# Raw two-layer GNN kernel: per-block duplicate merging, indirect gather and accumulating scatter, node MLP and two layer norms, hand-written semaphores

A Trainium2 kernel in raw Bass, reviewed for correctness before it was run.

## The reference

~~~python
import numpy as np
import jax
import jax.numpy as jnp
def _softmax(x, axis=-1):
    return jax.nn.softmax(x, axis=axis)
def _gelu(x):
    return jax.nn.gelu(x, approximate=True)
def _silu(x):
    return jax.nn.silu(x)
def _sigmoid(x):
    return jax.nn.sigmoid(x)
def _layernorm(x, axis=-1, eps=1e-05):
    m = jnp.mean(x, axis=axis, keepdims=True)
    v = jnp.var(x, axis=axis, keepdims=True)
    return (x - m) / jnp.sqrt(v + eps)
def _scatter_add(tgt, idx, src, axis=0):
    return tgt.at[idx].add(src)
def _segment_sum(src, seg, n):
    return jax.ops.segment_sum(src, seg, n)
kernel_name = 'mk_gnn_resnorm_d2_gnn_r32_a20d9f'
def setup_inputs(seed: int=0):
    np.random.seed(seed)
    _w = jnp.asarray
    def _rec_inputs():
        import jax
        import jax.numpy as jnp
        _gk = jax.random.key(seed)
        x = -0.0001006 + 1 * jax.random.normal(jax.random.fold_in(_gk, 1), (50000, 96), jnp.float32)
        src = jax.random.randint(jax.random.fold_in(_gk, 2), (50000,), 0, 50000, jnp.int32)
        dst = jnp.minimum((50000 * jax.random.uniform(jax.random.fold_in(_gk, 3), (50000,)) ** 2.0).astype(jnp.int32), 49999)
        _o = jnp.argsort(dst, stable=True)
        src = src[_o]
        dst = dst[_o]
        edge_attr_96 = 5.93493e-05 + 1.00006 * jax.random.normal(jax.random.fold_in(_gk, 11), (50000, 96), jnp.float32)
        edge_weight = jax.random.uniform(jax.random.fold_in(_gk, 13), (50000,), jnp.float32, 0.0, 0.999998)
        return (x, src, dst, edge_attr_96, edge_weight)
    x, src, dst, edge_attr_96, edge_weight = _rec_inputs()
    def _L0_gnn_setup():
        import jax, jax.numpy as jnp
        import numpy as np
        N_NODES = 50000
        N_EDGES = 25000
        NIN = 96
        NOUT = 96
        key = jax.random.key(seed)
        ks = jax.random.split(key, 10)
        s = 1.0 / np.sqrt(NIN)
        so = 1.0 / np.sqrt(NOUT)
        return {'x': jax.random.normal(ks[0], (N_NODES, NIN), dtype=jnp.float32), 'edge_index': jax.random.randint(ks[1], (2, N_EDGES), 0, N_NODES, dtype=jnp.int64), 'edge_attr': jax.random.normal(ks[2], (N_EDGES, NIN), dtype=jnp.float32), 'W_edge': jax.random.uniform(ks[3], (NIN, NIN), jnp.float32, -s, s), 'b_edge': jax.random.uniform(ks[4], (NIN,), jnp.float32, -s, s), 'eps': jnp.zeros((), dtype=jnp.float32), 'W1': jax.random.uniform(ks[5], (NOUT, NIN), jnp.float32, -s, s), 'b1': jax.random.uniform(ks[6], (NOUT,), jnp.float32, -s, s), 'W2': jax.random.uniform(ks[7], (NOUT, NOUT), jnp.float32, -so, so), 'b2': jax.random.uniform(ks[8], (NOUT,), jnp.float32, -so, so)}
    _L0_gnn_all = _L0_gnn_setup()
    _L0_gnn_in = {k: v for k, v in _L0_gnn_all.items() if k in ('W_edge', 'b_edge', 'eps', 'W1', 'b1', 'W2', 'b2')}
    del _L0_gnn_all
    def _L1_gnn_setup():
        import jax, jax.numpy as jnp
        import numpy as np
        N_NODES = 50000
        N_EDGES = 25000
        D_FEAT = 96
        key = jax.random.key(seed)
        k1, k2, k3 = jax.random.split(key, 3)
        X = jax.random.normal(k1, (N_NODES, D_FEAT), dtype=jnp.float32)
        edge_index = jax.random.randint(k2, (2, N_EDGES), 0, N_NODES, dtype=jnp.int64)
        edge_weight = jax.random.uniform(k3, (N_EDGES,), dtype=jnp.float32)
        return {'X': X, 'edge_index': edge_index, 'edge_weight': edge_weight}
    _L1_gnn_all = _L1_gnn_setup()
    _L1_gnn_in = {k: v for k, v in _L1_gnn_all.items() if k in ()}
    del _L1_gnn_all
    return {'x': x, 'src': src, 'dst': dst, 'edge_attr_96': edge_attr_96, 'edge_weight': edge_weight, 'L0_gnn_W_edge': _L0_gnn_in['W_edge'], 'L0_gnn_b_edge': _L0_gnn_in['b_edge'], 'L0_gnn_eps': _L0_gnn_in['eps'], 'L0_gnn_W1': _L0_gnn_in['W1'], 'L0_gnn_b1': _L0_gnn_in['b1'], 'L0_gnn_W2': _L0_gnn_in['W2'], 'L0_gnn_b2': _L0_gnn_in['b2']}
def reference(x, src, dst, edge_attr_96, edge_weight, L0_gnn_W_edge, L0_gnn_b_edge, L0_gnn_eps, L0_gnn_W1, L0_gnn_b1, L0_gnn_W2, L0_gnn_b2):
    import jax
    import jax.numpy as jnp
    def _L0_gnn_ref(x, edge_index, edge_attr, W_edge, b_edge, eps, W1, b1, W2, b2):
        import jax, jax.numpy as jnp
        import numpy as np
        N_NODES = 50000
        N_EDGES = 25000
        NIN = 96
        NOUT = 96
        ea = edge_attr @ W_edge.T + b_edge
        src, dst = (edge_index[0], edge_index[1])
        msg = jax.nn.relu(x[src] + ea)
        aggr = jax.ops.segment_sum(msg, dst, num_segments=N_NODES)
        h = (1.0 + eps) * x + aggr
        h = jax.nn.relu(h @ W1.T + b1)
        return h @ W2.T + b2
    def _L1_gnn_ref(X, edge_index, edge_weight):
        import jax, jax.numpy as jnp
        import numpy as np
        N_NODES = 50000
        N_EDGES = 25000
        D_FEAT = 96
        dst, src = (edge_index[0], edge_index[1])
        messages = edge_weight[:, None] * X[src]
        out = jax.ops.segment_sum(messages, dst, num_segments=X.shape[0])
        return out
    edge_index = jnp.stack([src, dst])
    x = _layernorm(x + _L0_gnn_ref(x, edge_index, edge_attr_96, L0_gnn_W_edge, L0_gnn_b_edge, L0_gnn_eps, L0_gnn_W1, L0_gnn_b1, L0_gnn_W2, L0_gnn_b2), axis=-1)
    x = _layernorm(x + _L1_gnn_ref(x, edge_index, edge_weight), axis=-1)
    return x
_drawn_inputs = setup_inputs
def setup_inputs(seed=0):
    import zlib
    import numpy as np
    out = dict(_drawn_inputs(seed))
    spreads = {}
    factors = {'L0_gnn_b_edge': 3.245}
    for name, (base, spread) in spreads.items():
        noise = np.random.default_rng([zlib.crc32(name.encode()), seed]).standard_normal(out[name].shape)
        drawn = base * np.exp(spread * noise) if base else spread * noise
        out[name] = jnp.asarray(drawn.astype(out[name].dtype))
    for name, factor in factors.items():
        out[name] = (out[name] * factor).astype(out[name].dtype)
    return out
~~~

## The kernel

A first version; none has passed the check yet.

The kernel runs both message-passing layers over blocks of 640 edges or nodes, in two slots, with one hand-synchronised program per engine. In each block a comparison matrix merges messages with equal destinations onto the last one. The other lanes are sent to private spare rows, so the accumulating scatter never repeats a row. Between the two scatters the node phase applies the MLP, the residual and the layer norm, and seeds `agg1` with the result. A skewed loop order lets the gather and match of one block overlap the sums and scatter of the block before.

~~~python
import concourse.bass as bass
from concourse import mybir
from contextlib import ExitStack
def gnn_kernel(nc, x, src, dst, edge_attr, edge_weight, w_edge_t, b_edge, eps, w1_t, b1, w2_t, b2, out):
    fp32 = mybir.dt.float32
    i32 = mybir.dt.int32
    ALU = mybir.AluOpType
    ACT = mybir.ActivationFunctionType
    AX = mybir.AxisListType
    N, D = x.shape
    E = src.shape[0]
    assert N == E
    P = 128
    G = 5
    BLK = G * P
    NB = N // BLK
    TAIL = N - NB * BLK
    PAIRS = NB // 2
    assert NB % 2 == 0 and 0 < TAIL <= P
    SPARE = BLK
    LN_EPS = 1e-5
    BANK = 512
    def full(a, width):
        return a[0:NB * BLK, :].rearrange("(b p g) d -> b p (g d)", p=P, g=G)
    def last(a):
        return a[NB * BLK:N, :]
    col = lambda a: a.rearrange("(n o) -> n o", o=1)
    src_c, dst_c, w_c = col(src), col(dst), col(edge_weight)
    agg0 = nc.dram_tensor("agg0", [N + SPARE, D], fp32, kind="Internal").ap()
    h_all = nc.dram_tensor("h_all", [N, D], fp32, kind="Internal").ap()
    agg1 = nc.dram_tensor("agg1", [N + SPARE, D], fp32, kind="Internal").ap()
    ctx = ExitStack()
    with ctx:
        def sb(name, shape, dt=fp32):
            return ctx.enter_context(nc.sbuf_tensor(name, shape, dt))
        def pb(name, shape):
            return ctx.enter_context(nc.psum_tensor(name, shape, fp32))
        def sem(name):
            return ctx.enter_context(nc.semaphore(name))
        ident = sb("ident", [P, P])
        after = sb("after", [P, BLK])
        spare_f = sb("spare_f", [P, G])
        spare_i = sb("spare_i", [P, G], i32)
        we = sb("we", [D + 1, D])
        w1 = sb("w1", [D, D])
        w2 = sb("w2", [D + 1, D])
        b1c = sb("b1c", [D, 1])
        eps1 = sb("eps1", [P, 1])
        lneps = sb("lneps", [P, 1])
        zeros = sb("zeros", [P, 4800])
        key_col = sb("key_col", [P, 2, G], i32)
        key_row = sb("key_row", [P, 2, BLK], i32)
        get_col = sb("get_col", [P, 2, G], i32)
        wgt = sb("wgt", [P, 2, G])
        attr = sb("attr", [P, 2, G * D])
        attr_t = [sb(f"attr_t{s}", [D + 1, BLK]) for s in range(2)]
        got = sb("got", [P, 2, G * D])
        pre = sb("pre", [P, 2, G * D])
        msg = sb("msg", [P, 2, G * D])
        same = sb("same", [P, 2, G * BLK])
        count = sb("count", [P, 2, G])
        is_last = sb("is_last", [P, 2, G])
        off_spare = sb("off_spare", [P, 2, G])
        off_last = sb("off_last", [P, 2, G])
        put_col = sb("put_col", [P, 2, G], i32)
        sums = sb("sums", [P, 2, G * D])
        xin = sb("xin", [P, 2, G * D])
        ain = sb("ain", [P, 2, G * D])
        hin = sb("hin", [P, 2, G * D])
        h_t = sb("h_t", [D, BLK])
        hid_t = sb("hid_t", [D + 1, BLK])
        y = sb("y", [P, G * D])
        sq = sb("sq", [P, G * D])
        tot = sb("tot", [P, G])
        mean = sb("mean", [P, G])
        var = sb("var", [P, G])
        std = sb("std", [P, G])
        rstd = sb("rstd", [P, G])
        res = sb("res", [P, 2, G * D])
        wide = [pb(f"wide{s}", [P, 2 * BANK]) for s in range(2)]
        mid = [pb(f"mid{s}", [P, BANK]) for s in range(2)]
        tot_ps = [pb(f"tot_ps{s}", [P, BANK]) for s in range(2)]
        s_pool_go = sem("s_pool_go")
        s_sp_go = sem("s_sp_go")
        s_wts = sem("s_wts")
        s_const = sem("s_const")
        s_iota = sem("s_iota")
        s_spare = sem("s_spare")
        s_eps = sem("s_eps")
        s_zero = sem("s_zero")
        s_cleared = sem("s_cleared")
        s_ones = sem("s_ones")
        class Edge:
            def __init__(self, tag):
                self.key_in = [sem(f"{tag}_key_in{s}") for s in range(2)]
                self.get_in = [sem(f"{tag}_get_in{s}") for s in range(2)]
                self.load_in = [sem(f"{tag}_load_in{s}") for s in range(2)]
                self.got_in = [sem(f"{tag}_got_in{s}") for s in range(2)]
                self.put_done = [sem(f"{tag}_put_done{s}") for s in range(2)]
                self.matched = sem(f"{tag}_matched")
                self.dve = sem(f"{tag}_dve")
                self.put_ready = sem(f"{tag}_put_ready")
                self.attr_tp = sem(f"{tag}_attr_tp")
                self.attr_ts = sem(f"{tag}_attr_ts")
                self.ea_mm = sem(f"{tag}_ea_mm")
                self.added = sem(f"{tag}_added")
                self.msg_ready = sem(f"{tag}_msg_ready")
                self.sum_mm = sem(f"{tag}_sum_mm")
                self.sums_ready = sem(f"{tag}_sums_ready")
        class Node:
            def __init__(self, tag):
                self.x_in = [sem(f"{tag}_x_in{s}") for s in range(2)]
                self.stored = [sem(f"{tag}_stored{s}") for s in range(2)]
                self.h = sem(f"{tag}_h")
                self.tp = sem(f"{tag}_tp")
                self.ts = sem(f"{tag}_ts")
                self.hid_mm = sem(f"{tag}_hid_mm")
                self.hid = sem(f"{tag}_hid")
                self.out_mm = sem(f"{tag}_out_mm")
                self.y = sem(f"{tag}_y")
                self.tot = sem(f"{tag}_tot")
                self.mean = sem(f"{tag}_mean")
                self.cent = sem(f"{tag}_cent")
                self.sq = sem(f"{tag}_sq")
                self.var = sem(f"{tag}_var")
                self.std = sem(f"{tag}_std")
                self.rstd = sem(f"{tag}_rstd")
                self.res = sem(f"{tag}_res")
        e0, e1 = Edge("e0"), Edge("e1")
        n0, n1 = Node("n0"), Node("n1")
        def had(i, s, back):
            return not isinstance(i, int) or 2 * i + s >= back
        def skewed(eng, lead, follow):
            lead(0, 0, G, P)
            def pair(i):
                lead(i, 1, G, P)
                follow(i, 0, G, P)
                lead(i + 1, 0, G, P)
                follow(i, 1, G, P)
            pair(0)
            with eng.Fori(1, PAIRS - 1) as i:
                pair(i)
            lead(PAIRS - 1, 1, G, P)
            follow(PAIRS - 1, 0, G, P)
            lead(PAIRS, 0, 1, TAIL)
            follow(PAIRS - 1, 1, G, P)
            follow(PAIRS, 0, 1, TAIL)
        def straight(eng, step):
            step(0, 0, G, P)
            step(0, 1, G, P)
            with eng.Fori(1, PAIRS) as i:
                step(i, 0, G, P)
                step(i, 1, G, P)
            step(PAIRS, 0, 1, TAIL)
        def dram(a, i, s, tiles):
            return full(a, None)[2 * i + s, :, :] if tiles == G else last(a)
        def row_of(a, i, s, tiles):
            flat = a.rearrange("(o n) -> o n", o=1)
            if tiles == G:
                r = a[0:NB * BLK].rearrange("(b o n) -> b o n", o=1, n=BLK)[2 * i + s, :, :]
                return r.to_broadcast([P, BLK])
            return flat[:, NB * BLK:N].to_broadcast([TAIL, TAIL])
        def slot_total(i, n, tiles, m=None):
            return 16 * n * (i + 1) if tiles == G else 16 * n * i + 16 * (n if m is None else m)
        CW = 4800
        chunks = []
        at, total = 0, (N + SPARE) * D
        flat0 = agg0.rearrange("n d -> (n d)")
        while at < total:
            w = min(CW, (total - at) // P)
            chunks.append((at, w))
            at += P * w
        assert at == total
        CLEARS = len(chunks) + 1
        block = ctx.enter_context(nc.Block())
        @block.sync
        def _(sp):
            sp.dma_start(we[0:D, :], w_edge_t).then_inc(s_wts, 16)
            sp.dma_start(we[D:D + 1, :], b_edge).then_inc(s_wts, 16)
            sp.dma_start(w1[:, :], w1_t).then_inc(s_wts, 16)
            sp.dma_start(w2[0:D, :], w2_t).then_inc(s_wts, 16)
            sp.dma_start(w2[D:D + 1, :], b2).then_inc(s_wts, 16)
            sp.dma_start(b1c[:, :], b1).then_inc(s_wts, 16)
            sp.dma_start(eps1[:, :], eps.to_broadcast([P, 1])).then_inc(s_wts, 16)
            def load_edges(e, key_1d, get_1d, key, get, i, s, tiles, rows):
                w = tiles
                if had(i, s, 2):
                    used = 16 * G * i
                    done = 2 * i + s - 1
                    sp.wait_ge(e.put_ready, done)
                    if e is e0:
                        sp.wait_ge(e.attr_tp, done)
                    else:
                        sp.wait_ge(e.msg_ready, done)
                    sp.sem_inc(s_sp_go, 1)
                    sp.wait_ge(e.got_in[s], used)
                sp.dma_start(get_col[0:rows, s, 0:w], dram(get, i, s, tiles)).then_inc(e.get_in[s], 16)
                sp.dma_start(key_col[0:rows, s, 0:w], dram(key, i, s, tiles)).then_inc(e.key_in[s], 16)
                sp.dma_start(key_row[0:rows, s, 0:tiles * rows],
                             row_of(key_1d, i, s, tiles)).then_inc(e.key_in[s], 16)
                if e is e0:
                    sp.dma_start(attr[0:rows, s, 0:w * D],
                                 dram(edge_attr, i, s, tiles)).then_inc(e.load_in[s], 16)
                else:
                    sp.dma_start(wgt[0:rows, s, 0:w], dram(w_c, i, s, tiles)).then_inc(e.load_in[s], 16)
            straight(sp, lambda *b: load_edges(e0, dst, src, dst_c, src_c, *b))
            sp.wait_ge(e0.put_done[1], 16 * G * PAIRS)
            sp.wait_ge(e0.put_done[0], 16 * G * PAIRS + 16)
            def load_nodes(i, s, tiles, rows):
                if had(i, s, 2):
                    sp.wait_ge(n0.y, 2 * i + s - 1)
                sp.dma_start(xin[0:rows, s, 0:tiles * D], dram(x, i, s, tiles)).then_inc(n0.x_in[s], 16)
                sp.dma_start(ain[0:rows, s, 0:tiles * D], dram(agg0[0:N, :], i, s, tiles)).then_inc(n0.x_in[s], 16)
            straight(sp, load_nodes)
            straight(sp, lambda *b: load_edges(e1, src, dst, src_c, dst_c, *b))
            sp.wait_ge(e1.put_done[1], 16 * G * PAIRS)
            sp.wait_ge(e1.put_done[0], 16 * G * PAIRS + 16)
            def load_final(i, s, tiles, rows):
                if had(i, s, 2):
                    sp.wait_ge(n1.cent, 2 * i + s - 1)
                sp.dma_start(ain[0:rows, s, 0:tiles * D], dram(agg1[0:N, :], i, s, tiles)).then_inc(n1.x_in[s], 16)
            straight(sp, load_final)
        @block.gpsimd
        def _(pool):
            nc.gpsimd.memset(ident[:, :], 1.0).then_inc(s_const, 1)
            nc.gpsimd.memset(after[:, :], 1.0).then_inc(s_const, 1)
            pool.wait_ge(s_const, 2)
            nc.gpsimd.affine_select(out=ident[:, :], in_=ident[:, :], compare_op=ALU.is_equal, fill=0.0,
                                    base=0, pattern=[[-1, P]], channel_multiplier=1).then_inc(s_const, 1)
            nc.gpsimd.affine_select(out=after[:, :], in_=after[:, :], compare_op=ALU.is_ge, fill=0.0,
                                    base=0, pattern=[[1, BLK]], channel_multiplier=-1).then_inc(s_const, 1)
            nc.gpsimd.iota(spare_i[:, :], pattern=[[P, G]], base=N, channel_multiplier=1).then_inc(s_iota, 1)
            def gather(e, table, i, s, tiles, rows):
                if had(i, s, 2):
                    used = 2 * i + s - 1
                loaded = 16 * (i + 1)
                pool.wait_ge(e.get_in[s], loaded)
                if had(i, s, 2):
                    pool.wait_ge(e.added if e is e0 else e.msg_ready, used)
                pool.sem_inc(s_pool_go, 1)
                for g in range(tiles):
                    nc.gpsimd.indirect_dma_start(
                        got[0:rows, s, g * D:(g + 1) * D], None, table,
                        bass.IndirectOffsetOnAxis(ap=get_col[0:rows, s, g:g + 1], axis=0),
                    ).then_inc(e.got_in[s], 16)
            def scatter(e, table, i, s, tiles, rows):
                ready = 2 * i + s + 1
                landed = 16 * G * (i + s)
                pool.wait_ge(s_cleared, 16 * CLEARS)
                if had(i, s, 1):
                    pool.wait_ge(e.put_done[1 - s], landed)
                pool.wait_ge(e.put_ready, ready)
                pool.wait_ge(e.sums_ready, ready)
                pool.sem_inc(s_pool_go, 1)
                for g in range(tiles):
                    nc.gpsimd.indirect_dma_start(
                        table, bass.IndirectOffsetOnAxis(ap=put_col[0:rows, s, g:g + 1], axis=0),
                        sums[0:rows, s, g * D:(g + 1) * D], None, compute_op=ALU.add,
                    ).then_inc(e.put_done[s], 16)
            skewed(pool, lambda *b: gather(e0, x, *b), lambda *b: scatter(e0, agg0, *b))
            pool.wait_ge(n0.stored[1], 32 * PAIRS)
            pool.wait_ge(n0.stored[0], 32 * PAIRS + 32)
            skewed(pool, lambda *b: gather(e1, h_all, *b), lambda *b: scatter(e1, agg1, *b))
        @block.scalar
        def _(act):
            act.wait_ge(s_zero, 1)
            for at, w in chunks:
                act.dma_start(flat0[at:at + P * w].rearrange("(p w) -> p w", p=P), zeros[:, 0:w]).then_inc(s_cleared, 16)
            act.dma_start(agg1[N:N + SPARE, :].rearrange("(p g) d -> p (g d)", p=P),
                          zeros[:, 0:SPARE // P * D]).then_inc(s_cleared, 16)
            def attr_to_sbuf(i, s, tiles, rows):
                act.wait_ge(e0.attr_tp, 2 * i + s + 1)
                if had(i, s, 2):
                    act.wait_ge(e0.ea_mm, 2 * i + s - 1)
                nc.scalar.copy(attr_t[s][0:D, 0:(tiles - 1) * P + rows],
                               wide[s][0:D, 0:(tiles - 1) * P + rows]).then_inc(e0.attr_ts, 1)
            def sums_to_sbuf(e, i, s, tiles, rows):
                act.wait_ge(e.sum_mm, 2 * i + s + 1)
                if had(i, s, 2):
                    act.wait_ge(e.put_done[s], 16 * G * i)
                nc.scalar.copy(sums[0:rows, s, 0:tiles * D], tot_ps[s][0:rows, 0:tiles * D]).then_inc(e.sums_ready, 1)
            def messages(i, s, tiles, rows):
                act.wait_ge(e0.added, 2 * i + s + 1)
                if had(i, s, 2):
                    act.wait_ge(e0.sum_mm, 2 * i + s - 1)
                nc.scalar.activation(msg[0:rows, s, 0:tiles * D], pre[0:rows, s, 0:tiles * D],
                                     ACT.Relu).then_inc(e0.msg_ready, 1)
                sums_to_sbuf(e0, i, s, tiles, rows)
            skewed(act, attr_to_sbuf, messages)
            def to_sbuf(i, s, tiles, rows):
                m = (tiles - 1) * P + rows
                act.wait_ge(n0.tp, 2 * i + s + 1)
                if had(i, s, 1):
                    act.wait_ge(n0.hid_mm, 2 * i + s)
                nc.scalar.copy(h_t[:, 0:m], wide[0][0:D, 0:m]).then_inc(n0.ts, 1)
                act.wait_ge(n0.hid_mm, 2 * i + s + 1)
                if had(i, s, 1):
                    act.wait_ge(n0.out_mm, 2 * i + s)
                nc.scalar.activation(hid_t[0:D, 0:m], wide[1][0:D, 0:m], ACT.Relu,
                                     bias=b1c[:, 0:1]).then_inc(n0.hid, 1)
            def norm(n, i, s, tiles, rows):
                act.wait_ge(n.cent, 2 * i + s + 1)
                if had(i, s, 1):
                    act.wait_ge(n.var, 2 * i + s)
                nc.scalar.activation(sq[0:rows, 0:tiles * D], y[0:rows, 0:tiles * D], ACT.Square).then_inc(n.sq, 1)
                act.wait_ge(n.var, 2 * i + s + 1)
                if had(i, s, 1):
                    act.wait_ge(n.rstd, 2 * i + s)
                nc.scalar.activation(std[0:rows, 0:tiles], var[0:rows, 0:tiles], ACT.Sqrt,
                                     bias=lneps[0:rows, 0:1], scale=1.0 / D).then_inc(n.std, 1)
            def store(n, tables, i, s, tiles, rows):
                act.wait_ge(n.res, 2 * i + s + 1)
                for t in tables:
                    act.dma_start(dram(t, i, s, tiles), res[0:rows, s, 0:tiles * D]).then_inc(n.stored[s], 16)
            def norm_and_store0(*b):
                norm(n0, *b)
                store(n0, (h_all, agg1[0:N, :]), *b)
            act.wait_ge(s_eps, 1)
            skewed(act, to_sbuf, norm_and_store0)
            straight(act, lambda *b: sums_to_sbuf(e1, *b))
            def norm_and_store1(*b):
                norm(n1, *b)
                store(n1, (out,), *b)
            straight(act, norm_and_store1)
            act.wait_ge(n1.stored[1], 16 * PAIRS)
            act.wait_ge(n1.stored[0], 16 * PAIRS + 16)
        @block.vector
        def _(dve):
            nc.vector.memset(zeros[:, :], 0.0).then_inc(s_zero, 1)
            nc.vector.memset(attr_t[0][D:D + 1, :], 1.0).then_inc(s_ones, 1)
            nc.vector.memset(attr_t[1][D:D + 1, :], 1.0).then_inc(s_ones, 1)
            nc.vector.memset(hid_t[D:D + 1, :], 1.0).then_inc(s_ones, 1)
            nc.vector.memset(lneps[:, :], LN_EPS).then_inc(s_eps, 1)
            dve.wait_ge(s_iota, 1)
            nc.vector.tensor_copy(spare_f[:, :], spare_i[:, :]).then_inc(s_spare, 1)
            dve.wait_ge(s_wts, 16 * 7)
            nc.vector.tensor_scalar(eps1[:, :], eps1[:, :], 1.0, None, ALU.add).then_inc(s_spare, 1)
            dve.wait_ge(s_spare, 2)
            dve.wait_ge(s_const, 4)
            def match(e, i, s, tiles, rows):
                dve.wait_ge(e.key_in[s], 32 * (i + 1))
                if had(i, s, 2):
                    dve.wait_ge(e.sum_mm, 2 * i + s - 1)
                    dve.wait_ge(e.put_done[s], 16 * G * i)
                by_tile = key_row[0:rows, s, 0:tiles * rows].rearrange("k (p g) -> k g p", g=tiles)
                for g in range(tiles):
                    m = tiles - g
                    ins = nc.vector.scalar_tensor_tensor(
                        out=same[0:rows, s, g * BLK + g * P:g * BLK + g * P + (m - 1) * P + rows]
                            .rearrange("k (g p) -> k g p", g=m),
                        in0=by_tile[:, g:, :], scalar=key_col[0:rows, s, g:g + 1],
                        in1=after[0:rows, 0:(m - 1) * P + rows].rearrange("k (g p) -> k g p", g=m),
                        op0=ALU.is_equal, op1=ALU.mult, accum_out=count[0:rows, s, g:g + 1])
                ins.then_inc(e.matched, 1)
                dve.wait_ge(e.matched, 2 * i + s + 1)
                nc.vector.tensor_scalar(is_last[0:rows, s, 0:tiles], count[0:rows, s, 0:tiles], 1.0, None,
                                        ALU.is_equal)
                nc.vector.tensor_tensor(off_spare[0:rows, s, 0:tiles], key_col[0:rows, s, 0:tiles],
                                        spare_f[0:rows, 0:tiles], ALU.subtract).then_inc(e.dve, 1)
                dve.wait_ge(e.dve, 4 * i + 2 * s + 1)
                nc.vector.tensor_tensor(off_last[0:rows, s, 0:tiles], off_spare[0:rows, s, 0:tiles],
                                        is_last[0:rows, s, 0:tiles], ALU.mult).then_inc(e.dve, 1)
                dve.wait_ge(e.dve, 4 * i + 2 * s + 2)
                nc.vector.tensor_tensor(put_col[0:rows, s, 0:tiles], off_last[0:rows, s, 0:tiles],
                                        spare_f[0:rows, 0:tiles], ALU.add).then_inc(e.put_ready, 1)
            def got_total(i, s, tiles):
                return 16 * G * (i + 1) if tiles == G else 16 * G * i + 16
            def add(i, s, tiles, rows):
                dve.wait_ge(e0.ea_mm, 2 * i + s + 1)
                dve.wait_ge(e0.got_in[s], got_total(i, s, tiles))
                if had(i, s, 2):
                    dve.wait_ge(e0.msg_ready, 2 * i + s - 1)
                nc.vector.tensor_tensor(pre[0:rows, s, 0:tiles * D], mid[s][0:rows, 0:tiles * D],
                                        got[0:rows, s, 0:tiles * D], ALU.add).then_inc(e0.added, 1)
            skewed(dve, lambda *b: match(e0, *b), add)
            def form_h(i, s, tiles, rows):
                dve.wait_ge(n0.x_in[s], 32 * (i + 1))
                if had(i, s, 2):
                    dve.wait_ge(n0.tp, 2 * i + s - 1)
                nc.vector.scalar_tensor_tensor(
                    out=hin[0:rows, s, 0:tiles * D], in0=xin[0:rows, s, 0:tiles * D], scalar=eps1[0:rows, 0:1],
                    in1=ain[0:rows, s, 0:tiles * D], op0=ALU.mult, op1=ALU.add).then_inc(n0.h, 1)
            def norm(n, values, i, s, tiles, rows):
                cut = lambda a: a[0:rows, 0:tiles * D].rearrange("p (g d) -> p g d", g=tiles)
                wide_of = lambda a: a[0:rows, 0:tiles].unsqueeze(2).to_broadcast([rows, tiles, D])
                nc.vector.tensor_reduce(out=tot[0:rows, 0:tiles], in_=cut(values), axis=AX.X, op=ALU.add).then_inc(n.tot, 1)
                dve.wait_ge(n.tot, 2 * i + s + 1)
                nc.vector.tensor_scalar(mean[0:rows, 0:tiles], tot[0:rows, 0:tiles], 1.0 / D, None,
                                        ALU.mult).then_inc(n.mean, 1)
                dve.wait_ge(n.mean, 2 * i + s + 1)
                nc.vector.tensor_tensor(cut(y), cut(values), wide_of(mean), ALU.subtract).then_inc(n.cent, 1)
                dve.wait_ge(n.sq, 2 * i + s + 1)
                nc.vector.tensor_reduce(out=var[0:rows, 0:tiles], in_=cut(sq), axis=AX.X, op=ALU.add).then_inc(n.var, 1)
                dve.wait_ge(n.std, 2 * i + s + 1)
                nc.vector.reciprocal(rstd[0:rows, 0:tiles], std[0:rows, 0:tiles]).then_inc(n.rstd, 1)
                dve.wait_ge(n.rstd, 2 * i + s + 1)
                if had(i, s, 2):
                    dve.wait_ge(n.stored[s], (32 if n is n0 else 16) * i)
                nc.vector.tensor_tensor(cut(res[:, s, :]), cut(y), wide_of(rstd), ALU.mult).then_inc(n.res, 1)
                dve.wait_ge(n.res, 2 * i + s + 1)
            def finish0(i, s, tiles, rows):
                dve.wait_ge(n0.out_mm, 2 * i + s + 1)
                nc.vector.tensor_tensor(y[0:rows, 0:tiles * D], mid[s][0:rows, 0:tiles * D],
                                        xin[0:rows, s, 0:tiles * D], ALU.add).then_inc(n0.y, 1)
                dve.wait_ge(n0.y, 2 * i + s + 1)
                norm(n0, y, i, s, tiles, rows)
            skewed(dve, form_h, finish0)
            def weigh(i, s, tiles, rows):
                dve.wait_ge(e1.load_in[s], 16 * (i + 1))
                dve.wait_ge(e1.got_in[s], got_total(i, s, tiles))
                if had(i, s, 2):
                    dve.wait_ge(e1.sum_mm, 2 * i + s - 1)
                nc.vector.tensor_tensor(
                    msg[0:rows, s, 0:tiles * D].rearrange("p (g d) -> p g d", g=tiles),
                    got[0:rows, s, 0:tiles * D].rearrange("p (g d) -> p g d", g=tiles),
                    wgt[0:rows, s, 0:tiles].unsqueeze(2).to_broadcast([rows, tiles, D]), ALU.mult).then_inc(e1.msg_ready, 1)
            skewed(dve, lambda *b: match(e1, *b), weigh)
            def finish1(i, s, tiles, rows):
                dve.wait_ge(n1.x_in[s], 16 * (i + 1))
                norm(n1, ain[:, s, :], i, s, tiles, rows)
            straight(dve, finish1)
        @block.tensor
        def _(pe):
            pe.wait_ge(s_const, 4)
            pe.wait_ge(s_wts, 16 * 7)
            pe.wait_ge(s_ones, 3)
            def edge_linear(i, s, tiles, rows):
                pe.wait_ge(e0.load_in[s], 16 * (i + 1))
                if had(i, s, 2):
                    pe.wait_ge(e0.attr_ts, 2 * i + s - 1)
                for g in range(tiles):
                    ins = nc.tensor.transpose(wide[s][0:D, g * P:g * P + rows], attr[0:rows, s, g * D:(g + 1) * D],
                                              ident[0:rows, 0:rows])
                ins.then_inc(e0.attr_tp, 1)
                pe.wait_ge(e0.attr_ts, 2 * i + s + 1)
                if had(i, s, 2):
                    pe.wait_ge(e0.added, 2 * i + s - 1)
                for g in range(tiles):
                    ins = nc.tensor.matmul(mid[s][0:rows, g * D:(g + 1) * D], attr_t[s][:, g * P:g * P + rows],
                                           we[:, :], start=True, stop=True)
                ins.then_inc(e0.ea_mm, 1)
            def block_sums(e, i, s, tiles, rows):
                pe.wait_ge(e.matched, 2 * i + s + 1)
                pe.wait_ge(e.msg_ready, 2 * i + s + 1)
                if had(i, s, 2):
                    pe.wait_ge(e.sums_ready, 2 * i + s - 1)
                for g in range(tiles):
                    for k in range(g + 1):
                        ins = nc.tensor.matmul(tot_ps[s][0:rows, g * D:(g + 1) * D],
                                               same[0:rows, s, k * BLK + g * P:k * BLK + g * P + rows],
                                               msg[0:rows, s, k * D:(k + 1) * D], start=(k == 0), stop=(k == g))
                ins.then_inc(e.sum_mm, 1)
            skewed(pe, edge_linear, lambda *b: block_sums(e0, *b))
            def hidden(i, s, tiles, rows):
                m = (tiles - 1) * P + rows
                pe.wait_ge(n0.h, 2 * i + s + 1)
                if had(i, s, 1):
                    pe.wait_ge(n0.ts, 2 * i + s)
                for g in range(tiles):
                    ins = nc.tensor.transpose(wide[0][0:D, g * P:g * P + rows], hin[0:rows, s, g * D:(g + 1) * D],
                                              ident[0:rows, 0:rows])
                ins.then_inc(n0.tp, 1)
                pe.wait_ge(n0.ts, 2 * i + s + 1)
                if had(i, s, 1):
                    pe.wait_ge(n0.hid, 2 * i + s)
                for at in range(0, m, BANK):
                    to = min(m, at + BANK)
                    ins = nc.tensor.matmul(wide[1][0:D, at:to], w1[:, :], h_t[:, at:to], start=True, stop=True)
                ins.then_inc(n0.hid_mm, 1)
            def project(i, s, tiles, rows):
                pe.wait_ge(n0.hid, 2 * i + s + 1)
                if had(i, s, 2):
                    pe.wait_ge(n0.y, 2 * i + s - 1)
                for g in range(tiles):
                    ins = nc.tensor.matmul(mid[s][0:rows, g * D:(g + 1) * D], hid_t[:, g * P:g * P + rows],
                                           w2[:, :], start=True, stop=True)
                ins.then_inc(n0.out_mm, 1)
            straight(pe, lambda *b: (hidden(*b), project(*b)))
            straight(pe, lambda *b: block_sums(e1, *b))
def kernel(x, src, dst, edge_attr_96, edge_weight, L0_gnn_W_edge, L0_gnn_b_edge, L0_gnn_eps, L0_gnn_W1, L0_gnn_b1,
           L0_gnn_W2, L0_gnn_b2):
    import numpy as np
    import concourse.bacc as bacc
    from concourse import mybir as mb
    from concourse.bass_utils import run_bass_kernel_spmd
    laid_out = {
        "x": x, "src": src, "dst": dst, "edge_attr": edge_attr_96, "edge_weight": edge_weight,
        "w_edge_t": np.asarray(L0_gnn_W_edge).T, "b_edge": np.asarray(L0_gnn_b_edge).reshape(1, -1),
        "eps": np.asarray(L0_gnn_eps).reshape(1, 1), "w1_t": np.asarray(L0_gnn_W1).T,
        "b1": np.asarray(L0_gnn_b1).reshape(-1, 1), "w2_t": np.asarray(L0_gnn_W2).T,
        "b2": np.asarray(L0_gnn_b2).reshape(1, -1),
    }
    nc = bacc.Bacc("TRN2", target_bir_lowering=False, num_devices=1)
    arrays, args = {}, []
    for name, a in laid_out.items():
        a = np.ascontiguousarray(a)
        arrays[f"in_{name}"] = a
        args.append(nc.dram_tensor(f"in_{name}", a.shape, mb.dt.from_np(a.dtype), kind="ExternalInput").ap())
    out = nc.dram_tensor("out_h", x.shape, mb.dt.float32, kind="ExternalOutput").ap()
    gnn_kernel(nc, *args, out)
    r = run_bass_kernel_spmd(nc, [arrays], core_ids=[0])
    return r.results[0]["out_h"]
~~~

## The check

The check is the build for the chip, then a run in the instruction-level simulator with its race detector on. The run must end, and the outputs must be finite and agree with the reference within bounds. The ways it can end:

A. it passes
B. a data race: two accesses to the same memory (SBUF, PSUM or DRAM) that nothing orders, a PSUM bank conflict among them
C. a semaphore race: a wait that different increments can meet, or an increment or clear that is not ordered with a wait and can change what the wait sees
D. deadlock or hang: instructions wait on each other for ever, whether the build finds the cycle, the simulator stops, or the run times out
E. NaN or inf turns up in an output or on the way
F. wrong values: finite, but they differ from the reference by more than the check allows
G. a read of memory that was never written or still holds another tile's data, or an access out of bounds
H. the build refuses the kernel: no space, an operand or instruction that the hardware rules do not allow, or a check of the builder such as low-precision accumulation
I. the chip stops the program with an error

## The review, before the run

Sizes: NB=78, PAIRS=39, TAIL=80, so there are 79 blocks and the tail is (39, slot 0). `skewed` and `straight` both cover all 79.

**Merging.** `after[k,c]` is 1 for c>=k, so `same` links (k,g) to every later equal key in (tile, partition) order. `count==1` marks the last one, and that lane of `tot_ps` holds the full sum. `put_col` is the key or N+128g+p. The maximum is 50639 against 50640 rows, exact in fp32. The 640 targets of a block are distinct, so its five unordered scatters touch disjoint rows. Blocks are serialised by `pool.wait_ge(e.put_done[1 - s], landed)`: 80i for slot 0 and 80(i+1) for slot 1, both correct.

**Clears.** 50640·96 splits into seven chunks of 128·4800 and one of 128·4380. With the `agg1` spare rows that makes 9 DMAs, and the scatter waits for 144.

**Edge slot reuse (block B against B-2).**
- `key_*`: `put_ready`. `attr`: `attr_tp`. `wgt`: `msg_ready`. `get_col`: `got_in` at 80i. Safe.
- `got`: `added` or `msg_ready`. `pre`: `msg_ready`. `msg` and `same`: `sum_mm`. `sums` and `put_col`: `put_done`. Safe.
- `e.dve` rises by two per block, so 4i+2s+1 and 4i+2s+2 match.
- Each shared DMA semaphore is waited at its full total. The next increments can start only after the earlier waiter has passed.

**PSUM.** Two `wide` tensors (two banks each), two `mid` and two `tot_ps` use exactly eight banks. Transposes start at multiples of 128 and the hidden matmul splits at 512, so none crosses a bank. Accumulation groups in a bank run one after another. By the Trainium skill's PSUM page, a later start clears written-bits and leaves earlier results intact. Reuse is guarded by `attr_ts`, `added`, `sums_ready`, `ts`, `hid` and `y`.

**Phase changes.** These mostly lack a direct wait, so they rest on transitivity.
- `project` first reuses `mid[0]` after `n0.h`, which DVE raises after every `add`.
- The e1 `match` reuses `same` and `put_col` after `n0.x_in`, which SP issues only after the final `put_done`.
- `b1c` reaches ACT through PE's `s_wts` wait and `hid_mm`.
- `res` in the last phase follows `n0.stored`, then Pool, then `got_in`.
- Final totals agree: `stored[0]` 1280, `stored[1]` 1248, `put_done[0]` 3136.

**Deadlock.** `match(2)` needs `put_done(0)`. Pool reaches `scatter(0)` before `gather(2)`, and its sums need only `add(0)`, which precedes `match(2)`. Node phase: ACT runs `to_sbuf(1)` before norm 0. That needs `hidden(1)`, fed by `form_h(1)`, which precedes `finish0(0)`. No cycle found.

**Same-engine hazards.** Dependent DVE pairs are separated by waits. In `match`, only the last of the five comparisons increments `matched`, and `is_last` has no increment of its own. Both rely on in-order completion on DVE. The `tot`, `mean`, `rstd` and `y` reuses are each covered.

**Layout and numerics.** Edge and node layouts agree on b·640+5p+g. The second layer correctly swaps `src` and `dst`. The ones row at partition 96 carries `b_edge` and `b2`. Variance uses scale 1/D plus epsilon. Tail reads stay inside written rows. SBUF use is near 110 KB per partition, and 88 semaphores are declared.

**Least trust.** First, the five concurrent accumulating scatters: a detector that took each indirect write as the whole table would report a race, although the real rows are disjoint. Second, the comparison `scalar_tensor_tensor`: an int32 `[P,1]` scalar, int32 `in0`, fp32 `in1` and `accum_out`. The Trainium skill's DVE scalar-operand page allows the int32 pointer scalar. The builder may be stricter, and the count depends on `accum_out` summing. Register pressure from loop-dependent waits and addresses is a smaller risk.

Chances: A 0.51, B 0.16, C 0.04, D 0.04, E 0.02, F 0.06, G 0.03, H 0.13, I 0.01.

Forecast: A.

## The result

The version passed the check.

## Why

The result shows that the build, the race detector and the value comparison all accepted this version. No earlier try and no run with a part left out is shown. The reasons below come from the code, and every slip named is not run.

**Unique rows inside one block.** `same` links a lane to every equal key at or after it, so `count` is 1 only on the last lane of each key. All other lanes go to `N+128g+p`, one private row each. The 640 targets of a full block therefore differ, and the five scatters need no order among themselves. Sending the non-last lanes to the real key would repeat rows, and additions would be lost. That is the Trainium skill's rule for scatters in "DMA: Bandwidth & Descriptors".

**Order between blocks.** Neighbouring blocks can hold the same destination. `landed = 16 * G * (i + s)` makes slot 0 wait for 80·i on `put_done[1]` and slot 1 for 80·(i+1) on `put_done[0]`. Each is the full total of the preceding block. With `16 * G * i` in both slots, slot 1's own wait would no longer cover the block just before it. The order would then rest on the next block's `match`, whose `put_done[s]` wait DVE passes before the `add` or `weigh` that feeds this scatter. The tail has no next block, so its scatter has no such second chain: without its own wait, two read-modify-writes of one row could overlap.

**Totals on shared DMA semaphores.** Five gathers share `got_in[s]`, and `got_total` asks for all five: 80·(i+1), or 80·39+16 = 3136 at the tail. The next gather into that slot is held by `e.added` or `e.msg_ready` from two blocks earlier, so its increments cannot fill the count early. SP takes the full 3120 and 3136 of `put_done` before it reads `agg0` or `agg1`.

**Accumulation in one bank.** In `block_sums` the loop over `k` is inside the loop over `g`. Each group ends before the next `start=(k == 0)` clears the bank's written-bits. With the loops exchanged, a later start would clear the bits of an open group, whose next matmul would overwrite its partial sum.

**Phase changes.** No first block of a later phase waits directly on the earlier readers. For `same`, `put_col` and `msg`, DVE has already passed `dve.wait_ge(n0.x_in[s], 32 * (i + 1))`. SP issued those loads only after the last `put_done`. For `got`, Pool waits on `n0.stored` at 1248 and 1280. Those stores follow `n0.res`, which DVE raises after every `add`. Without SP's two `put_done` waits, node loads could read `agg0` early and the chain for `put_col` would be gone; PE's reads of `same` and `msg` would still be ordered through `n0.out_mm`.

**Spare rows.** The clears cover all 50640 rows of `agg0` and the 640 spare rows of `agg1`. The scatter waits for 16·9 = 144. Without the `agg1` clear, the accumulate would read DRAM that was never written.

**Progress.** Pool issues gather(0), gather(1), scatter(0) and then gather(2). DVE runs match(0), match(1), add(0) and then match(2). match(2) needs `put_done[0]` of scatter(0), which needs only work placed before match(2).

**What is not settled.** A passing run does not show exactly how wide the race detector takes an indirect write to be, only that it did not take these scatters as the whole table. The increments on `s_sp_go` and `s_pool_go` meet no wait in the code. Whether they are needed is not run.

## On a chip

The page "DMA: Bandwidth & Descriptors" says that transfers below 512 B make the SDMA do read-modify-write. The scattered rows are 96 fp32 values, or 384 B, and the page does not say whether bytes of neighbouring rows are involved, so five scatters in flight on adjacent rows deserve a comparison on a chip. "VectorE: DVE Perf Modes" treats an `accum_out` instruction as two, and nothing shown proves on silicon that the `matched` increment follows the second.

## The review in hindsight

The review was right. The deciding step was to treat the scatter as two questions. Rows inside a block were shown distinct ("The 640 targets of a block are distinct"), and blocks were shown serial from the totals "80i for slot 0 and 80(i+1) for slot 1". It then followed the phase changes through other engines' waits instead of expecting a direct wait for each buffer.

Its two least trusted places were fair. The scatter depended on how the detector sees indirect writes, and the comparison on whether the builder takes an int32 scalar with `accum_out` and sums it. The run accepted both, and agreement with the reference supports the summing reading.

Two small flaws did not matter. "SBUF use is near 110 KB per partition" is a little high, since the declared tensors add up to about 103,000 bytes. The review also counted `s_sp_go` and `s_pool_go` among the 88 semaphores without noting that nothing waits on them.

## What to carry to other kernels

For an accumulating scatter, check two things apart: that the indices within everything in flight together are distinct, and that each later scatter waits for the full completion total of the one before. Work the totals out per slot, tail included, because a partial count on a shared DMA semaphore does not tell which bytes have landed. Where a buffer passes from one phase to the next without its own wait, write out the chain of waits through the other engines and see that it reaches the last reader.
